# A change to a kernel

A Trainium2 kernel in raw Bass. Each change is traced through the code before it is run; then its result is given, and at the end why.

## The inputs

From the reference program:

~~~python
kernel_name = 'mk_adaln_d1_jaxref_r8_2f5bc7'
~~~

The reference program's inputs, by name, type and shape:

~~~text
L0_attn_x: float32 [16, 256, 128]
L0_attn_W_DQ: float32 [128, 32]
L0_attn_W_UQ: float32 [32, 128]
L0_attn_W_QR: float32 [32, 64]
L0_attn_W_DKV: float32 [128, 32]
L0_attn_W_UK: float32 [32, 128]
L0_attn_W_UV: float32 [32, 128]
L0_attn_W_KR: float32 [128, 4]
L0_attn_W_O: float32 [128, 128]
L0_ffn_norm_weight: float32 [128]
L0_ffn_router_weight: float32 [8, 128]
L0_ffn_gate_up_weight: float32 [8, 704, 128]
L0_ffn_down_weight: float32 [8, 128, 352]
L0_ffn_residual_alpha: float32 []
L0_c: float32 [16, 128]
L0_wmod: float32 [128, 768]
~~~

## The kernel

This version passes the check below. Parts that the changes do not touch are left out, as marked.

~~~python
import math
import numpy as np
import concourse.bass as bass
from concourse import mybir
from contextlib import ExitStack
B, S, D = 16, 256, 128
P = 128
T = S // P
H, DH, DR, DL = 16, 8, 4, 32
DQK = DH + DR
E, HID = 8, 352
HW = 3 * P
NT = B * T
NTOK = B * S
SG = 8
STATS_AFTER = {-1: 1, 0: 2, 1: 3}
LN_EPS, RMS_EPS = 1e-5, 1e-6
SCALE = 1.0 / math.sqrt(DQK)
E_HI = float(np.exp(np.float32(80.0) * np.float32(SCALE)))
E_LO = float(np.exp(np.float32(-80.0) * np.float32(SCALE)))
RG = 4
NQ = H // RG
ROWS = DH + 4 * DR
GROUP = 32
RR = H * DR + 3 * DR
STAGES = (-3, -2, -1, 0, 1, 2, 3)
VW = 32
HALF = 16
QBLK = NTOK // P + 1
QROWS = QBLK * P
DUMMY = E * QBLK
NBLK = (2 * NTOK) // P + E - 1
EARLY = 12
FIRST = 37
assert FIRST <= (EARLY * 2 * S - E * (P - 1)) // P
PAYW = D + 3
PADID = 1 << 20
C_ID, C_UT, C_ONE, C_MASK, C_TRIG = 0, 128, 256, 384, 512
C_IOTA = C_TRIG + 2 * S
C_BASE0 = C_IOTA + E
C_IDS = C_BASE0 + E
C_BLK = C_IDS + 4 * B
C_PAD = C_BLK + 1
CW = C_PAD + PAYW
W_DQ, W_DKV, W_UQR = 0, 128, 256
W_UKV = W_UQR + H * (DH + DR)
W_KR = W_UKV + 2 * H * DH
W_O = W_KR + 3 * DR
W_R = W_O + D
W_NW = W_R + E
W_AL = W_NW + 1
W_CT = W_AL + 1
WW = W_CT + B
F_Q, F_R = 0, 128
F_K = F_R + RR
F_V = F_K + 128
FW = F_V + 128
def adaln_kernel(nc, x, consts, wsmall, wmod, gup, down, out):
    fp32, bf16 = mybir.dt.float32, mybir.dt.bfloat16
    i32, u32 = mybir.dt.int32, mybir.dt.uint32
    ALU, ACT, AX = mybir.AluOpType, mybir.ActivationFunctionType, mybir.AxisListType
    queue = nc.dram_tensor("queue", [(DUMMY + 1) * P, PAYW], fp32).ap()
    ydram = nc.dram_tensor("ydram", [2 * NTOK, D], fp32).ap()
    qdram = nc.dram_tensor("qdram", [2, ROWS, RG, NQ, S], fp32).ap()
    kdram = nc.dram_tensor("kdram", [2, ROWS, RG, NQ, S], fp32).ap()
    modrow = nc.dram_tensor("modrow", [B, 4 * D], fp32).ap()
    ctx = ExitStack()
    with ctx:
        def sb(name, shape, dt=fp32):
            return ctx.enter_context(nc.sbuf_tensor(name, shape, dt))
        def sem(name):
            return ctx.enter_context(nc.semaphore(name))
# ... lines 73 to 95 left out
        alpha = sb("alpha", [P, 1])
        bc = sb("bc", [P, 2, 3 * D])
        xn = sb("xn", [P, T * D])
        hT = sb("hT", [P, 2, S])
        cont = sb("cont", [P, 2, 2, S])
        rope = sb("rope", [RR, 2, 2, S])
        stq = sb("stq", [P, 2, NQ, S])
        stk = sb("stk", [P, 2, NQ, S])
        va = sb("va", [P, 2, T, H * VW])
        pt = sb("pt", [P, NQ, RG, 2 * S])
        ot = sb("ot", [P, 2, S])
        rden = sb("rden", [P, T * H])
        at = sb("at", [P, T, H * DH])
        aTs = sb("aTs", [P, S])
        wog = sb("wog", [P, D])
# ... lines 111 to 137 left out
        SC = ctx.enter_context(nc.psum_tensor("SC", [P, RG, 512], fp32))
        OB, FA, FB, BK = (ctx.enter_context(nc.psum_tensor(n, [P, 512], fp32)) for n in ("OB", "FA", "FB", "BK"))
        ident = cst[:, C_ID:C_ID + P]
        names = """cst_in x_in0 x_in ws_in wm_in w_in bc_in0 bc_in1 modrow_out dummy_out
            z_va z_half bf_ready fold_done fold_ready st6_ready shift1_ready mv1_ready rstd1_ready
            sil_ready mod_done modt_ready
            mod_step mrow_ready sign_ready stat_step base_init
            xn_ready xT_done hT_ready cont_done rope_done v_done cont_ready rope_ready v_ready stq0 stq1 stk0 stk1
            sc_done exp_done clip_done pv_done o_ready ot_done rden_ready norm_done at_done ats_ready wog_ready
            wo_done x2_ready st2_ready mv2_ready ve2_ready rstd2_ready t1_ready h2_ready h2t_done h2ts_ready
            ss_ready ve3_ready rstd3_ready pl_ready root3_ready cols_ready own_ready lg_done lg_ready mx_ready mi_ready
            oh_ready tot_ready dif_ready ex_ready rank_done pos_ready bank_free pd_ready w_ready
            den_ready q_out k_out dest_ready c0_ready id_ready scat0 scat1""".split()
        s = {n: sem(n) for n in names}
        stq_in, stk_in = [s["stq0"], s["stq1"]], [s["stk0"], s["stk1"]]
        bc_in, scat = [s["bc_in0"], s["bc_in1"]], [s["scat0"], s["scat1"]]
        DMA = 16
        def need(eng, sm, value):
            if isinstance(value, int) and value <= 0:
                return
            eng.wait_ge(sm, value)
        def apart(eng):
            eng.wait_ge(s["cst_in"], DMA)
        def schedule(emit):
            for i in range(-3, B):
                emit(i, *[0 <= i - behind < B for behind in STAGES])
        def batches(i):
            return [i - behind for behind in STAGES]
        def par(b):
            return b % 2
        def half(b):
            return b // 2
        def xtile(b, t=0, n=T):
            return slice((b * T + t) * D, (b * T + t + n) * D)
        def col(b):
            return slice(b, b + 1)
        NE1 = E - 1
        XBUF = 12
        DEEP = 3
# ... lines 177 to 193 left out
        ysb = sb("ysb", [P, XBUF, D])
        gba = stq[:, :, :, :].rearrange("p a j n -> p (a j n)").rearrange("p (b d) -> p b d", d=D)
        NCH = 8
        TCH = NT // NCH
        ybuf = [pt[:, 2 * n:2 * n + 2, :, :].rearrange("p j i c -> p (j i c)") for n in range(2)]
        GUB, XP, YP = (SC[:, 0:2, :], SC[:, 2:4, :]), FA, OB
        names2 = """table_step table_ready pad_ready padded z_wgu wgu_ready gba_in xt_done xts_ready gu_done
            sg_ready hid_ready y_done y_ready yin0 yin1 yin2 yin3 yin4 yin5 yin6 yin7
            sum1 sum2 sum3 out_done""".split()
        s.update({n: sem(n) for n in names2})
        xb_in = [sem(f"xb_in{n}") for n in range(XBUF)]
        yscat = [sem(f"yscat{n}") for n in range(XBUF)]
        def slot(b):
            return b % XBUF
        def uses(b):
            return b // XBUF
        REGS = 4
        def listed(b, kind):
            j, part = (b, 0) if b < FIRST else (b - FIRST, 1)
            return bi[j:j + 1, part, kind:kind + 1]
        def expert_registers(eng):
            experts = [eng.alloc_register(f"expert{n}") for n in range(REGS)]
            def load(b):
                if b >= NBLK:
                    return
                if b in (0, FIRST):
                    need(eng, s["table_ready"], 1 + (b == FIRST))
                eng.reg_load([experts[b % REGS]], listed(b, 0))
            def expert(b):
                return nc.snap(experts[b % REGS]).with_bounds(min_val=0, max_val=E - 1)
            return load, expert
        block = ctx.enter_context(nc.Block())
        @block.sync
        def _(sp):
            xv = x.rearrange("b (t p) d -> p (b t) d", p=P)
            xs = xall[:, :].rearrange("p (n d) -> p n d", d=D)
            sp.dma_start(xs[:, 0:8, :], xv[:, 0:8, :]).then_inc(s["x_in0"], DMA)
            sp.dma_start(ws[:, :], wsmall).then_inc(s["ws_in"], DMA)
            sp.dma_start(wm[:, :], wmod).then_inc(s["wm_in"], DMA)
            sp.dma_start(cst[:, :], consts).then_inc(s["cst_in"], DMA)
            for n in range(1, 4):
                sp.dma_start(xs[:, 8 * n:8 * n + 8, :], xv[:, 8 * n:8 * n + 8, :]).then_inc(s["x_in"], DMA)
            sp.wait_ge(s["mrow_ready"], 1)
            sp.dma_start(modrow, mrow[:, :]).then_inc(s["modrow_out"], DMA)
            sp.wait_ge(s["cst_in"], DMA)
            sp.dma_start(queue[DUMMY * P:(DUMMY + 1) * P, :], cst[:, C_PAD:C_PAD + PAYW]).then_inc(s["dummy_out"], DMA)
            sp.wait_ge(s["modrow_out"], DMA)
            def load_bc(a):
                apart(sp)
                need(sp, s["h2_ready"], a - 1)
                src = modrow[col(a), 0:3 * D].to_broadcast([P, 3 * D])
                sp.dma_start(bc[:, par(a), :], src).then_inc(bc_in[par(a)], DMA)
            def section(dram, f, first, rows):
                return dram[par(f)][first:first + rows].rearrange("r i j n -> (r i j) n")
            def keys_out(f):
                need(sp, s["cont_ready"], f + 1)
                need(sp, stk_in[par(f)], half(f) * (DMA * RG))
                sp.dma_start(section(kdram, f, 0, DH), cont[:, par(f), 1, :]).then_inc(s["k_out"], DMA)
                need(sp, s["rope_ready"], f + 1)
                for c in range(2):
                    rows = kdram[par(f)][DH + 2 * DR * c:DH + 2 * DR * (c + 1)].rearrange("r i j n -> r (i j) n")
                    src = rope[H * DR + DR * c:H * DR + DR * c + 2 * DR, par(f), c:c + 1, :]
                    sp.dma_start(rows, src.to_broadcast([2 * DR, H, S])).then_inc(s["k_out"], DMA)
            def queries_out(f):
                need(sp, stq_in[par(f)], half(f) * (DMA * RG))
                sp.dma_start(section(qdram, f, 0, DH), cont[:, par(f), 0, :]).then_inc(s["q_out"], DMA)
                for n in range(2):
                    rows = section(qdram, f, DH + 2 * DR * n, 2 * DR).rearrange("(c p) n -> p c n", c=2)
                    sp.dma_start(rows, rope[0:H * DR, par(f), :, :]).then_inc(s["q_out"], DMA)
            def stack(dram, dst, arrived, written, f):
                need(sp, s[written], 3 * DMA * (f + 1))
                need(sp, s["sc_done"], NQ * f - NQ)
                for i in range(RG):
                    sp.dma_start(dst[GROUP * i:GROUP * i + ROWS, par(f), :, :], dram[par(f)][:, i])\
                      .then_inc(arrived[par(f)], DMA)
            def emit(i, pre, front, vproj, attn, back, norm, route):
                g, f, v, a, r, u, q = batches(i)
                if vproj:
                    stack(kdram, stk, stk_in, "k_out", v)
                    stack(qdram, stq, stq_in, "q_out", v)
                if front:
                    keys_out(f)
                if attn and a < B - 1:
                    load_bc(a)
                if front:
                    queries_out(f)
                if i == B - 2:
                    sp.dma_start(gu[:, :], gup).then_inc(s["w_in"], DMA)
                    sp.dma_start(dn[:, :], down).then_inc(s["w_in"], DMA)
            schedule(emit)
            def load(b):
                _, rows = nc.values_load_multi_w_load_instructions(
                    listed(b, 1), engines=[mybir.EngineType.SP], min_val=0, max_val=DUMMY * P)
                need(sp, yscat[slot(b)], uses(b) * DMA)
                sp.dma_start(xb[:, slot(b), :], queue[bass.ds(rows[0], P), :]).then_inc(xb_in[slot(b)], DMA)
            def pad(e):
                _, rows = nc.values_load_multi_w_load_instructions(
                    padi[0:1, e:e + 1], engines=[mybir.EngineType.SP], min_val=0, max_val=DUMMY * P - P)
                sp.dma_start(queue[bass.ds(rows[0], P), :], cst[:, C_PAD:C_PAD + PAYW]).then_inc(s["padded"], DMA)
            def queues_begun():
                sp.wait_ge(scat[0], EARLY // 2 * 4 * DMA)
                sp.wait_ge(scat[1], EARLY // 2 * 4 * DMA)
            def queues_written():
                sp.wait_ge(scat[0], B // 2 * 4 * DMA)
                sp.wait_ge(scat[1], B // 2 * 4 * DMA)
                sp.wait_ge(s["dummy_out"], DMA)
                sp.wait_ge(s["padded"], E * DMA)
            sp.wait_ge(s["table_ready"], 1)
            queues_begun()
            for b in range(3):
                load(b)
            load_bc(B - 1)
            for b in range(3, 22):
                load(b)
            sp.wait_ge(s["pad_ready"], 1)
            for e in range(E):
                load(22 + e)
                pad(e)
            for b in range(22 + E, FIRST):
                load(b)
            sp.wait_ge(s["sc_done"], NQ * B)
            gb_rows = modrow[:, 3 * D:4 * D].rearrange("(o b) d -> o b d", o=1)
            sp.dma_start(gba[:, :, :], gb_rows.to_broadcast([P, B, D])).then_inc(s["gba_in"], DMA)
            sp.wait_ge(s["table_ready"], 2)
            queues_written()
# ... lines 319 to 335 left out
        def _(pe):
# ... lines 337 to 342 left out
            pe.wait_ge(s["cst_in"], DMA)
            def fold():
                pe.wait_ge(s["ws_in"], DMA)
                mm(FA[:, 0:F_K - 3 * DR], ws[0:DL, W_DQ:W_DQ + P], ws[0:DL, W_UQR:W_UKV], start=True, stop=True)
                mm(FB[:, 0:2 * H * DH], ws[0:DL, W_DKV:W_DKV + P], ws[0:DL, W_UKV:W_KR], start=True, stop=True)\
                    .then_inc(s["fold_done"], 1)
            fold()
            def scores(a, j):
                if j == 0:
                    need(pe, stq_in[par(a)], (half(a) + 1) * (DMA * RG))
                    need(pe, stk_in[par(a)], (half(a) + 1) * (DMA * RG))
                need(pe, s["exp_done"], NQ * a + j)
                for kt in range(T):
                    for i in range(RG):
                        at_ = slice(GROUP * i, GROUP * i + ROWS)
                        last = mm(SC[:, i, kt * S:S + kt * P], stk[at_, par(a), j, kt * P:(kt + 1) * P],
                                  stq[at_, par(a), j, kt * P:S], start=True, stop=True)
                last.then_inc(s["sc_done"], 1)
            def modulation_left():
                pe.wait_ge(s["modt_ready"], 1)
                pe.wait_ge(s["mrow_ready"], 1)
                pe.wait_ge(s["bf_ready"], 2)
            def values(a, j):
                need(pe, s["clip_done"], NQ * a + (j + 1))
                if j == 0:
                    need(pe, s["v_ready"], a + 1)
# ... lines 369 to 372 left out
                for kt in range(T):
                    for i in range(RG):
                        n = hf * (H // 2) + g * RG + i
                        last = mm(OB[VW * i:VW * i + VW, g * S + kt * P:(g + 1) * S],
                                  va[:, par(a), kt, n * VW:(n + 1) * VW], pt[:, j, i, kt * S:S + kt * P],
                                  start=(kt == 0 and hf == 0), stop=(kt == 1 and hf == 1))
                last.then_inc(s["pv_done"], 1)
            def ranks(q):
                need(pe, s["tot_ready"], q + 1)
                R = FB[:, 0:3 * E]
                mm(R[:, 0:E], ut_bf[:, :], tot[:, 0:E], start=True, stop=True)
                mm(R[:, E:2 * E], ut_bf[:, :], tot[:, E:2 * E], start=True, stop=False)
                mm(R[:, E:2 * E], one_bf[:, :], tot[:, 0:E], start=False, stop=True)
                mm(R[:, 2 * E:3 * E], one_bf[:, :], tot[:, 0:E], start=True, stop=False)
                mm(R[:, 2 * E:3 * E], one_bf[:, :], tot[:, E:2 * E], start=False, stop=True)\
                    .then_inc(s["rank_done"], 1)
            def outputs_back(r):
                need(pe, s["o_ready"], r + 1)
                need(pe, s["x2_ready"], r)
                for t in range(T):
                    for n in range(2):
                        last = nc.tensor.transpose(BK[:, (2 * t + n) * P:(2 * t + n + 1) * P],
                                                   ot[:, n, t * P:(t + 1) * P], ident)
                last.then_inc(s["ot_done"], 1)
            def normed_across(u, bank):
                need(pe, s["h2_ready"], u + 1)
                need(pe, s["h2ts_ready"], u)
                for t in range(T):
                    last = nc.tensor.transpose(bank[:, t * P:(t + 1) * P], h2[:, t, :], ident)
                last.then_inc(s["h2t_done"], 1)
            def attended_across(r):
                need(pe, s["norm_done"], r + 1)
                for t in range(T):
                    last = nc.tensor.transpose(BK[:, t * P:(t + 1) * P], at[:, t, :], ident)
                last.then_inc(s["at_done"], 1)
            def logits(u):
                need(pe, s["h2ts_ready"], u + 1)
                for t in range(T):
                    last = mm(FB[:, t * E:(t + 1) * E], h2Ts[:, t * P:(t + 1) * P],
                              ws[:, W_R:W_R + E], start=True, stop=True)
                last.then_inc(s["lg_done"], 1)
            def project(r):
                need(pe, s["ats_ready"], r + 1)
                need(pe, s["wog_ready"], r + 1)
                for t in range(T):
                    last = mm(BK[:, S + t * D:S + (t + 1) * D], aTs[:, t * P:(t + 1) * P], wog[:, :],
                              start=True, stop=True)
                last.then_inc(s["wo_done"], 1)
            def across(b):
                need(pe, xb_in[slot(b)], (uses(b) + 1) * DMA)
                need(pe, s["xts_ready"], b)
                if b == 0:
                    need(pe, s["h2ts_ready"], B - 2)
                nc.tensor.transpose(XP[:, 0:P], xb[:, slot(b), 0:D], ident).then_inc(s["xt_done"], 1)
            def emit(i, pre, front, vproj, attn, back, norm, route):
                g, f, v, a, r, u, q = batches(i)
                if front:
                    if i == -2:
                        pe.wait_ge(s["fold_ready"], 1)
                    need(pe, s["xn_ready"], f + 1)
                    need(pe, s["cont_ready"], f)
                    need(pe, s["h2ts_ready"], q + 1)
                    for t in range(T):
# ... lines 436 to 474 left out
                if norm:
                    if front:
                        need(pe, s["cont_ready"], f + 1)
                    normed_across(u, FA)
                if attn:
                    values(a, 0)
                if back:
                    attended_across(r)
                if attn:
                    scores(a, 3)
                if norm:
                    if vproj:
                        need(pe, s["v_ready"], v + 1)
                    else:
                        need(pe, s["bank_free"], q + 1)
                    logits(u)
                if back:
                    project(r)
                if attn:
                    values(a, 1)
            schedule(emit)
            load_expert, expert = expert_registers(pe)
            def gate_up(b):
                need(pe, s["wgu_ready"], b + 1)
                need(pe, s["xts_ready"], b + 1)
                need(pe, s["hid_ready"], b - 1)
                if b == 0:
                    need(pe, s["exp_done"], NQ * B)
                for n in range(2):
                    for c in range(3):
                        last = mm(GUB[b % 2][:, n, c * P:(c + 1) * P], wgu[:, b % 2, n, c * P:(c + 1) * P],
                                  xTs[:, b % DEEP, :], start=True, stop=True)
                last.then_inc(s["gu_done"], 1)
            def down_(b):
                need(pe, s["hid_ready"], b + 1)
                need(pe, s["y_ready"], b)
                if b == 0:
                    need(pe, s["o_ready"], B)
                e = expert(b)
                for n in range(3):
                    last = mm(YP[:, 0:D], hidT[:, b % DEEP, n * P:(n + 1) * P],
                              dn[:, bass.ds(e * (3 * D) + n * D, D)], start=(n == 0), stop=(n == 2))
                last.then_inc(s["y_done"], 1)
# ... lines 518 to 549 left out
                if n + 3 < NBLK:
                    across(n + 3)
                if n >= 1:
                    down_(n - 1)
                last_batches(n)
                load_expert(n + 2)
        @block.scalar
        def _(act):
            af = nc.scalar.activation
            act.wait_ge(s["ws_in"], DMA)
            af(scT[:, :], ws[:, W_CT:W_CT + B], ACT.Silu).then_inc(s["sil_ready"], 1)
            def exps(a, j):
                need(act, s["sc_done"], NQ * a + (j + 1))
                need(act, s["pv_done"], NQ * a + (j - 3))
                af(pt[:, j, :, 0:S + P], SC[:, :, 0:S + P], ACT.Exp, scale=SCALE).then_inc(s["exp_done"], 1)
            def copy_out(r):
                need(act, s["pv_done"], NQ * r + NQ)
                need(act, s["ot_done"], r)
                af(ot[:, :, :].rearrange("p g n -> p (g n)"), OB[:, :], ACT.Copy).then_inc(s["o_ready"], 1)
            def normalise(g):
                groups = {0: 1, SG // T: 2, SG // T + 2: NT // SG}
                if g in groups:
                    act.wait_ge(s["shift1_ready"], groups[g])
                need(act, s["xT_done"], g)
                for t in range(T):
                    cols = slice(g * T + t, g * T + t + 1)
                    last = af(xn[:, t * D:(t + 1) * D], xall[:, xtile(g, t, 1)], ACT.Identity,
                              scale=rstd1[:, cols], bias=shift1[:, cols])
                last.then_inc(s["xn_ready"], 1)
            def odds(q):
                need(act, s["dif_ready"], q + 1)
                af(ex[:, par(q), :], dif[:, par(q), :], ACT.Exp).then_inc(s["ex_ready"], 1)
            def squares(u):
                need(act, s["h2_ready"], u + 1)
                need(act, s["ve3_ready"], u)
                for t in range(T):
                    need(act, s["ss_ready"], 2 * u + t)
                    af(sqj[:, :], h2[:, t, :], ACT.Square, scale=D ** -0.5, accum_out=ss[:, t:t + 1])\
                        .then_inc(s["ss_ready"], 1)
            def normed_in(u, bank):
                need(act, s["h2t_done"], u + 1)
                need(act, s["lg_done"], u)
                af(h2Ts[:, :], bank[:, 0:S], ACT.Copy).then_inc(s["h2ts_ready"], 1)
            def attended_in(r):
                need(act, s["at_done"], r + 1)
                need(act, s["wo_done"], r)
                af(aTs[:, :], BK[:, 0:S], ACT.Copy).then_inc(s["ats_ready"], 1)
            def queue_rows(u):
                need(act, s["rstd3_ready"], u + 1)
                need(act, scat[par(u)], half(u) * (DMA * 4))
                for t in range(T):
                    last = af(pl[:, par(u), t, :, 0:D], h2[:, t:t + 1, :].to_broadcast([P, 2, D]), ACT.Copy,
                              scale=rstd3[:, t:t + 1])
                last.then_inc(s["pl_ready"], 1)
            load_expert, expert = expert_registers(act)
            def scaled(b):
                need(act, s["gu_done"], b - 1)
                af(wgu[:, b % 2, :, 0:HID],
                   gu[:, bass.ds(expert(b) * (2 * HID), 2 * HID)].rearrange("p (n h) -> p n h", n=2), ACT.Copy,
                   scale=ws[:, W_NW:W_NW + 1]).then_inc(s["wgu_ready"], 1)
            def gates(b):
                need(act, s["gu_done"], b + 1)
                need(act, s["hid_ready"], b - 1)
                af(sg[:, b % 2, :], GUB[b % 2][:, 0, 0:HW], ACT.Silu).then_inc(s["sg_ready"], 1)
            def emit(i, pre, front, vproj, attn, back, norm, route):
                g, f, v, a, r, u, q = batches(i)
                if front:
                    if i == -2:
                        act.wait_ge(s["modt_ready"], 1)
                    need(act, s["xT_done"], f + 1)
                    need(act, s["v_done"], f - 1)
                    af(hT[:, par(f), :], FA[:, 0:S], ACT.Identity, scale=ca1T[:, col(f)], bias=saT[:, col(f)])\
                        .then_inc(s["hT_ready"], 1)
                if attn:
                    exps(a, 0)
                if pre:
                    normalise(g)
                if back:
                    copy_out(r)
                if attn:
                    exps(a, 1)
                if front:
                    need(act, s["cont_done"], f + 1)
                    need(act, s["q_out"], 3 * DMA * (f - 1))
                    need(act, s["k_out"], 3 * DMA * (f - 1))
                    af(cont[:, par(f), :, :].rearrange("p c n -> p (c n)"), FA[:, :], ACT.Copy)\
                        .then_inc(s["cont_ready"], 1)
                if route:
                    odds(q)
                if norm:
                    squares(u)
                if attn:
                    exps(a, 2)
                if vproj:
                    if i == -1:
                        act.wait_ge(s["z_va"], 2)
                    need(act, s["v_done"], v + 1)
                    need(act, s["pv_done"], NQ * v - NQ)
                    for hf in range(2):
                        cols = slice(hf * (H // 2) * VW, (hf + 1) * (H // 2) * VW)
                        dst = va[:, par(v), :, cols].rearrange("p t (h w) -> p t h w", w=VW)
                        last = af(dst[:, :, :, hf * HALF:hf * HALF + DH],
                                  FB[:, 0:S].rearrange("p (t f h v) -> p t f h v", t=T, f=2, v=DH)[:, :, hf], ACT.Copy)
                    last.then_inc(s["v_ready"], 1)
                if norm:
                    normed_in(u, FA)
                if a == B - 1:
                    act.wait_ge(s["w_in"], 2 * DMA)
                    act.wait_ge(s["z_wgu"], 1)
                    load_expert(0)
                    load_expert(1)
                    scaled(0)
                if back:
                    attended_in(r)
                if a == B - 1:
                    scaled(1)
                if attn:
                    exps(a, 3)
                if norm:
                    queue_rows(u)
# ... lines 670 to 695 left out
        def _(dve):
            V = nc.vector
# ... lines 698 to 723 left out
            dve.wait_ge(s["fold_done"], 1)
            cp(wf[:, F_Q:F_K - 3 * DR], FA[:, 0:F_K - 3 * DR])
            cp(wf[:, F_K - 3 * DR:F_K], ws[:, W_KR:W_KR + 3 * DR])
            cp(wf[:, F_K:FW], FB[:, 0:2 * H * DH])
            ts(ws[:, W_R:W_R + E], ws[:, W_R:W_R + E], ws[:, W_NW:W_NW + 1], None, ALU.mult)\
                .then_inc(s["fold_ready"], 1)
# ... lines 730 to 738 left out
            for src, dst in ((0, 0), (3, 3)):
# ... lines 740 to 747 left out
                stt(out=mrow[:, dst * D:(dst + 1) * D], in0=mabs[:, :], scalar=0.5, in1=msgn[:, :],
                    op0=ALU.max, op1=ALU.mult).then_inc(s["mod_step" if dst == 0 else "mrow_ready"], 1)
                step += 3
            def clip(a, j):
                need(dve, s["exp_done"], NQ * a + (j + 1))
                diag = pt[:, j, :, :].rearrange("p i (n c) -> p (i n) c", c=2 * P)[:, :, 0:P]
                mask = cst[:, C_MASK:C_MASK + P].rearrange("p (o c) -> p o c", o=1).to_broadcast([P, 2 * RG, P])
                stt(out=diag, in0=diag, scalar=E_LO, in1=mask, op0=ALU.max, op1=ALU.min)
                off = pt[:, j, :, P:2 * P]
                ts(off, off, E_LO, E_HI, ALU.max, ALU.min).then_inc(s["clip_done"], 1)
            def residual(u):
                need(dve, s["ve2_ready"], u)
                need(dve, s["wo_done"], u + 1)
                tt(xall[:, xtile(u)], BK[:, S:S + T * D], xall[:, xtile(u)], ALU.add).then_inc(s["x2_ready"], 1)
            def second_stats(u):
                need(dve, s["x2_ready"], u + 1)
                for t in range(T):
                    last = V.bn_stats(st2[:, t, :], xall[:, xtile(u, t, 1)])
                last.then_inc(s["st2_ready"], 1)
                need(dve, s["st2_ready"], u + 1)
                for t in range(T):
                    last = V.bn_aggr(mv2[:, t, :], st2[:, t, :])
                last.then_inc(s["mv2_ready"], 1)
            def centre(u):
                need(dve, s["mv2_ready"], u + 1)
                need(dve, bc_in[par(u)], (half(u) + 1) * DMA)
                for t in range(T):
                    last = stt(out=t1[:, t, :], in0=xall[:, xtile(u, t, 1)], scalar=mv2[:, t, 0:1],
                               in1=bc[:, par(u), D:2 * D], op0=ALU.subtract, op1=ALU.mult)
                last.then_inc(s["t1_ready"], 1)
            def modulate(u):
                need(dve, s["t1_ready"], u + 1)
                need(dve, s["rstd2_ready"], u + 1)
                need(dve, s["pl_ready"], u)
                for t in range(T):
                    last = stt(out=h2[:, t, :], in0=t1[:, t, :], scalar=rstd2[:, t:t + 1],
                               in1=bc[:, par(u), 2 * D:3 * D], op0=ALU.mult, op1=ALU.add)
                last.then_inc(s["h2_ready"], 1)
            def choose(u):
                need(dve, s["lg_done"], u + 1)
# ... lines 788 to 805 left out
            def places(q):
                need(dve, s["rank_done"], q + 1)
                rank = FB[:, 0:3 * E]
                tt(pos[:, :, :], rank[:, 0:T * E].rearrange("p (t e) -> p t e", e=E),
                   base[:, :].rearrange("p (o e) -> p o e", o=1).to_broadcast([P, T, E]), ALU.add)\
                    .then_inc(s["pos_ready"], 1)
            def counts(q):
                need(dve, s["pos_ready"], q + 1)
                tt(base[:, :], FB[:, 2 * E:3 * E], base[:, :], ALU.add).then_inc(s["bank_free"], 1)
            def margins(q):
                need(dve, s["ex_ready"], q - 1)
                need(dve, s["rstd3_ready"], q + 1)
                need(dve, s["mx_ready"], q + 1)
                for t in range(T):
                    last = stt(out=dif[:, par(q), t:t + 1], in0=mx[:, t, 1:2], scalar=mx[:, t, 0:1],
                               in1=rstd3[:, t:t + 1], op0=ALU.subtract, op1=ALU.mult)
                last.then_inc(s["dif_ready"], 1)
            def own_places(q):
                need(dve, s["oh_ready"], q + 1)
                tt(pd[:, :, :, :], oh[:, par(q), :, :, :],
                   pos[:, :, :].rearrange("p t (o e) -> p t o e", o=1).to_broadcast([P, T, 2, E]), ALU.mult)\
                    .then_inc(s["pd_ready"], 1)
            heads = BK[:, :].rearrange("p (m w) -> p m w", w=HALF)
            def sums(r):
                need(dve, s["ot_done"], r + 1)
                need(dve, s["at_done"], r)
                V.reciprocal(rden[:, :], heads[:, :, DH]).then_inc(s["rden_ready"], 1)
            def attended(r):
                need(dve, s["rden_ready"], r + 1)
                tt(at[:, :, :].rearrange("p t (m w) -> p (t m) w", w=DH), heads[:, :, 0:DH],
                   rden[:, :].rearrange("p (m o) -> p m o", o=1).to_broadcast([P, T * H, DH]), ALU.mult)\
                    .then_inc(s["norm_done"], 1)
            def shares(q):
                need(dve, s["ex_ready"], q + 1)
                ts(den[:, :], ex[:, par(q), :], 1.0, None, ALU.add).then_inc(s["den_ready"], 1)
            def weights(q):
                need(dve, s["cols_ready"], q)
                need(dve, s["den_ready"], q + 1)
                V.reciprocal(wts[:, :, 0], den[:, :]).then_inc(s["c0_ready"], 1)
                need(dve, s["pd_ready"], q + 1)
                need(dve, scat[par(q)], half(q) * (DMA * 4))
                with nc.allow_low_precision(reason="whole numbers of rows, written as integers"):
                    V.tensor_reduce(dest[:, par(q), :], pd[:, :, :, :].rearrange("p t k e -> p (t k) e"),
                                    AX.X, ALU.add).then_inc(s["dest_ready"], 1)
                need(dve, s["c0_ready"], q + 1)
                tt(wts[:, :, 1], ex[:, par(q), :], wts[:, :, 0], ALU.mult)\
                    .then_inc(s["w_ready"], 1)
            steps = [0]
            def chain(ins):
                steps[0] += 1
                ins.then_inc(s["table_step"], 1)
                dve.wait_ge(s["table_step"], steps[0])
            J = cst[:, C_BLK:C_BLK + 1]
            def block_ends():
                chain(V.tensor_tensor_scan(bend[:, :], cst[:, C_ONE:C_ONE + E], nbf[:, :], 0.0, ALU.mult, ALU.add))
                chain(ts(wrow[:, :], nbf[:, :], -1.0, float(QBLK), ALU.mult, ALU.add))
            def block_experts():
                chain(ts(ge[:, :], bend[:, :], J, None, ALU.is_le))
                chain(V.tensor_reduce(bf_[:, 0:1], ge[:, 0:NE1], AX.X, ALU.add))
            def block_rows():
                chain(tt(gw[:, :], ge[:, 0:NE1], wrow[:, 0:NE1], ALU.mult))
                chain(V.tensor_reduce(bf_[:, 1:2], gw[:, :], AX.X, ALU.add))
            def first_counts():
                dve.wait_ge(s["bank_free"], EARLY)
                chain(tt(cnti[:, :], base[:, :], cst[:, C_BASE0:C_BASE0 + E], ALU.subtract))
            def first_blocks():
                chain(ts(cnti[:, :], cnti[:, :], P.bit_length() - 1, None, ALU.arith_shift_right))
                chain(cp(nbf[:, :], cnti[:, :]))
            def first_table():
                cp(bi[:, 0, 0:1], bf_[:, 0:1])
                ts(bi[:, 0, 1:2], bf_[:, 1:2], J, float(P), ALU.add, ALU.mult).then_inc(s["table_ready"], 1)
            def first_done():
                chain(ts(ends[:, :], bend[:, :], float(FIRST), None, ALU.min))
                cp(done[:, 0:1], ends[:, 0:1])
                chain(tt(done[:, 1:E], ends[:, 1:E], ends[:, 0:NE1], ALU.subtract))
            def left_counts():
                chain(ts(cnti[:, :], cnt[:, :], float(P - 1), None, ALU.add))
                chain(ts(cnti[:, :], cnti[:, :], P.bit_length() - 1, None, ALU.arith_shift_right))
            def left_blocks():
                chain(cp(nbf[:, :], cnti[:, :]))
                chain(tt(nbf[:, :], nbf[:, :], done[:, :], ALU.subtract))
            def left_weights():
                chain(tt(ends[:, 0:NE1], done[:, 1:E], done[:, 0:NE1], ALU.subtract))
                chain(tt(wrow[:, 0:NE1], wrow[:, 0:NE1], ends[:, 0:NE1], ALU.add))
            def left_rows():
                chain(ts(bf_[:, 1:2], bf_[:, 1:2], done[:, 0:1], J, ALU.add, ALU.add))
                chain(ts(bf_[:, 2:3], bf_[:, 1:2], -1.0, float(DUMMY), ALU.mult, ALU.add))
            def left_table():
                chain(stt(out=bf_[:, 3:4], in0=bf_[:, 2:3], scalar=ge[:, NE1:E], in1=bf_[:, 1:2],
                          op0=ALU.mult, op1=ALU.add))
                cp(bi[:, 1, 0:1], bf_[:, 0:1])
                ts(bi[:, 1, 1:2], bf_[:, 3:4], float(P), None, ALU.mult).then_inc(s["table_ready"], 1)
            def taken(b):
                need(dve, s["xt_done"], b + 1)
                need(dve, s["gu_done"], b - DEEP + 1)
                cp(xTs[:, b % DEEP, :], XP[:, 0:P]).then_inc(s["xts_ready"], 1)
                need(dve, yscat[slot(b)], uses(b) * DMA)
                ts(ysb[:, slot(b), :], xb[:, slot(b), 0:D], xb[:, slot(b), D + 2:D + 3], None, ALU.mult)\
                    .then_inc(s["own_ready"], 1)
            def emit(i, pre, front, vproj, attn, back, norm, route):
                g, f, v, a, r, u, q = batches(i)
                if norm:
                    residual(u)
                if back:
                    clip(r, 3)
                if norm:
                    second_stats(u)
                if route:
                    places(q)
                if norm:
                    centre(u)
                if route:
                    counts(q)
                if attn:
                    clip(a, 0)
                if q == EARLY - 1:
                    first_counts()
                if norm:
                    modulate(u)
                if route:
                    margins(q)
                if front:
                    need(dve, s["rope_done"], f + 1)
                    need(dve, s["q_out"], 3 * DMA * (f - 1))
                    need(dve, s["k_out"], 3 * DMA * (f - 1))
                    tt(rope[:, par(f), :, :], FB[0:RR, 0:S].rearrange("p (o n) -> p o n", o=1).to_broadcast([RR, 2, S]),
                       cst[0:RR, C_TRIG:C_TRIG + 2 * S].rearrange("p (c n) -> p c n", c=2), ALU.mult)\
                        .then_inc(s["rope_ready"], 1)
                if q == EARLY - 1:
                    first_blocks()
                if route:
                    own_places(q)
                if back:
                    sums(r)
                if q == EARLY - 1:
                    block_ends()
                if route:
                    shares(q)
                if back:
                    attended(r)
                if q == EARLY - 1:
                    block_experts()
                if route:
                    weights(q)
                if attn:
                    clip(a, 1)
                if q == EARLY - 1:
                    block_rows()
                if attn:
                    clip(a, 2)
                if q == EARLY - 1:
                    first_table()
                if norm:
                    choose(u)
                if i in STATS_AFTER:
                    dve.wait_ge(s["x_in"], 3 * DMA)
                    stats(STATS_AFTER[i])
            schedule(emit)
            def hidden(b):
                need(dve, s["sg_ready"], b + 1)
                need(dve, s["y_done"], b - DEEP + 1)
                tt(hidT[:, b % DEEP, :], sg[:, b % 2, :], GUB[b % 2][:, 1, 0:HW], ALU.mult).then_inc(s["hid_ready"], 1)
            def weighted(b):
                need(dve, s["y_done"], b + 1)
                need(dve, s["own_ready"], b + 1)
                stt(out=ysb[:, slot(b), :], in0=YP[:, 0:D], scalar=xb[:, slot(b), D:D + 1],
                    in1=ysb[:, slot(b), :], op0=ALU.mult, op1=ALU.add).then_inc(s["y_ready"], 1)
# ... lines 973 to 1059 left out
        def _(pool):
            G = nc.gpsimd
# ... lines 1062 to 1066 left out
            def finish_stats(m):
                grp = slice(m * SG, (m + 1) * SG)
                pool.wait_ge(s["mv1_ready"], m + 1)
                G.tensor_tensor(rstd1[:, grp], var1[:, grp], mhalf[:, 0:SG], ALU.pow).then_inc(s["rstd1_ready"], 1)
                pool.wait_ge(s["rstd1_ready"], m + 1)
                G.tensor_tensor(shift1[:, grp], nmean1[:, grp], rstd1[:, grp], ALU.mult)\
                    .then_inc(s["shift1_ready"], 1)
# ... lines 1074 to 1083 left out
            def second_root(u):
                need(pool, s["mv2_ready"], u + 1)
                G.tensor_tensor(ve2[:, :], mv2[:, :, 1], epst[:, 0:T], ALU.add).then_inc(s["ve2_ready"], 1)
                need(pool, s["ve2_ready"], u + 1)
                need(pool, s["h2_ready"], u)
                G.tensor_tensor(rstd2[:, :], ve2[:, :], mhalf[:, 0:T], ALU.pow).then_inc(s["rstd2_ready"], 1)
            def gated_projection(r):
                need(pool, bc_in[par(r)], (half(r) + 1) * DMA)
                need(pool, s["wo_done"], r)
                G.tensor_tensor(wog[:, :], ws[:, W_O:W_O + D], bc[:, par(r), 0:D], ALU.mult)\
                    .then_inc(s["wog_ready"], 1)
            def result_rows(q):
                need(pool, s["pl_ready"], q + 1)
                ids = cst[:, C_IDS + 2 * T * q:C_IDS + 2 * T * (q + 1)]
                G.tensor_copy(pl[:, par(q), :, :, D + 1].bitcast(i32),
                              ids.bitcast(i32).rearrange("p (t k) -> p t k", k=2)).then_inc(s["id_ready"], 1)
            def third_root(u):
                need(pool, s["ss_ready"], 2 * u + 2)
# ... lines 1102 to 1112 left out
            def shares_of(q):
                need(pool, s["w_ready"], q + 1)
                need(pool, s["root3_ready"], q + 1)
                G.tensor_tensor(pl[:, par(q), :, :, D], wts[:, :, :],
                                alpha[:, :].rearrange("p (t k) -> p t k", t=1).to_broadcast([P, T, 2]), ALU.mult)
                own = root3[:, par(q), :].rearrange("p (t k) -> p t k", k=1).to_broadcast([P, T, 2])
                G.tensor_tensor(pl[:, par(q), :, :, D + 2], wts[:, :, :], own, ALU.mult)\
                    .then_inc(s["cols_ready"], 1)
            def send(q, n):
                if n == 0:
                    shares_of(q)
                    need(pool, s["dest_ready"], q + 1)
                    need(pool, s["id_ready"], q + 1)
                    need(pool, s["cols_ready"], q + 1)
                G.indirect_dma_start(queue, bass.IndirectOffsetOnAxis(dest[:, par(q), n:n + 1], 0),
                                     pl[:, par(q), n // 2, n % 2, :], None).then_inc(scat[par(q)], DMA)
            def emit(i, pre, front, vproj, attn, back, norm, route):
                g, f, v, a, r, u, q = batches(i)
                sent = 0 <= q - 1
                if norm:
                    second_root(u)
                if sent:
                    send(q - 1, 2)
                if back:
                    gated_projection(r)
                if sent:
                    send(q - 1, 3)
                if route:
                    result_rows(q)
                if norm:
                    third_root(u)
                if route:
                    send(q, 0)
                    send(q, 1)
                if i in STATS_AFTER:
                    finish_stats(STATS_AFTER[i])
# ... lines 1149 to 1151 left out
            def results_out(b):
                need(pool, s["y_ready"], b + 1)
                pool.reg_add(bound, below, 1)
                G.indirect_dma_start(ydram, bass.IndirectOffsetOnAxis(xb[:, slot(b), D + 1:D + 2].bitcast(u32), 0),
                                     ysb[:, slot(b), :], None, bounds_check=bound, oob_is_err=False)\
                 .then_inc(yscat[slot(b)], DMA)
            def odds(q):
                need(pool, s["dif_ready"], q + 1)
                G.tensor_tensor(ex[:, par(q), :], ebase[:, :], dif[:, par(q), :], ALU.pow).then_inc(s["ex_ready"], 1)
            def roots(n):
                if n == 2:
                    third_root(14)
                if n == 5:
                    second_root(15)
                if n == 9:
                    third_root(15)
# ... lines 1168 to 1219 left out
def host_layout(a):
    w = np.zeros((P, WW), np.float32)
    def grouped(m, rows):
        return m.reshape(DL, NQ, RG, rows).transpose(0, 3, 2, 1).reshape(DL, H * rows)
    w[0:DL, W_DQ:W_DQ + D] = a["L0_attn_W_DQ"].T
# ... lines 1225 to 1241 left out
def kernel(**inputs):
# ... lines 1243 to 1249 left out
    args = [nc.dram_tensor(n, v.shape, mybir.dt.float32, kind="ExternalInput").ap() for n, v in arrays.items()]
    out = nc.dram_tensor("out", (B, S, D), mybir.dt.float32, kind="ExternalOutput").ap()
# ... lines 1252 to 1255 left out
~~~

## The check

Each version is built for the chip and then run in the instruction-level simulator with its race detector on. The run must end, and the outputs must be finite and agree with the reference within bounds. A version can fail by a data race, a semaphore race, a deadlock, NaN or inf, wrong values, a read of memory that it has not written, or a refusal by the build. The simulator fills memory that was never written with NaN and refuses most reads of bytes that still belong to an earlier tile.

## Change 1, to the kernel above

~~~diff
--- before.py
+++ after.py
@@ -147,7 +147,7 @@
             wo_done x2_ready st2_ready mv2_ready ve2_ready rstd2_ready t1_ready h2_ready h2t_done h2ts_ready
             ss_ready ve3_ready rstd3_ready pl_ready root3_ready cols_ready own_ready lg_done lg_ready mx_ready mi_ready
             oh_ready tot_ready dif_ready ex_ready rank_done pos_ready bank_free pd_ready w_ready
-            den_ready q_out k_out dest_ready c0_ready id_ready scat0 scat1""".split()
+            den_ready q_out q_out0 stq_first k_out dest_ready c0_ready id_ready scat0 scat1""".split()
         s = {n: sem(n) for n in names}
         stq_in, stk_in = [s["stq0"], s["stq1"]], [s["stk0"], s["stk1"]]
         bc_in, scat = [s["bc_in0"], s["bc_in1"]], [s["scat0"], s["scat1"]]
@@ -222,6 +222,36 @@
             def expert(b):
                 return nc.snap(experts[b % REGS]).with_bounds(min_val=0, max_val=E - 1)
             return load, expert
+        def queries_written(f):
+            return (s["q_out0"], 3 * DMA) if f == 0 else (s["q_out"], 3 * DMA * f)
+        def queries_arrived(a):
+            if a == 0:
+                return s["stq_first"], DMA * RG
+            return stq_in[par(a)], (half(a) + par(a)) * (DMA * RG)
+        def section(dram, f, first, rows):
+            return dram[par(f)][first:first + rows].rearrange("r i j n -> (r i j) n")
+        def keys_out(eng, f):
+            need(eng, s["cont_ready"], f + 1)
+            need(eng, stk_in[par(f)], half(f) * (DMA * RG))
+            eng.dma_start(section(kdram, f, 0, DH), cont[:, par(f), 1, :]).then_inc(s["k_out"], DMA)
+            need(eng, s["rope_ready"], f + 1)
+            for c in range(2):
+                rows = kdram[par(f)][DH + 2 * DR * c:DH + 2 * DR * (c + 1)].rearrange("r i j n -> r (i j) n")
+                src = rope[H * DR + DR * c:H * DR + DR * c + 2 * DR, par(f), c:c + 1, :]
+                eng.dma_start(rows, src.to_broadcast([2 * DR, H, S])).then_inc(s["k_out"], DMA)
+        def queries_out(eng, f):
+            if f >= 2:
+                need(eng, *queries_arrived(f - 2))
+            eng.dma_start(section(qdram, f, 0, DH), cont[:, par(f), 0, :]).then_inc(s["q_out" if f else "q_out0"], DMA)
+            for n in range(2):
+                rows = section(qdram, f, DH + 2 * DR * n, 2 * DR).rearrange("(c p) n -> p c n", c=2)
+                eng.dma_start(rows, rope[0:H * DR, par(f), :, :]).then_inc(s["q_out" if f else "q_out0"], DMA)
+        def stack(eng, dram, dst, arrived, written, f):
+            eng.wait_ge(*written)
+            need(eng, s["sc_done"], NQ * f - NQ)
+            for i in range(RG):
+                eng.dma_start(dst[GROUP * i:GROUP * i + ROWS, par(f), :, :], dram[par(f)][:, i])\
+                   .then_inc(arrived, DMA)
         block = ctx.enter_context(nc.Block())
         @block.sync
         def _(sp):
@@ -237,46 +267,16 @@
             sp.dma_start(modrow, mrow[:, :]).then_inc(s["modrow_out"], DMA)
             sp.wait_ge(s["cst_in"], DMA)
             sp.dma_start(queue[DUMMY * P:(DUMMY + 1) * P, :], cst[:, C_PAD:C_PAD + PAYW]).then_inc(s["dummy_out"], DMA)
-            sp.wait_ge(s["modrow_out"], DMA)
-            def load_bc(a):
-                apart(sp)
-                need(sp, s["h2_ready"], a - 1)
-                src = modrow[col(a), 0:3 * D].to_broadcast([P, 3 * D])
-                sp.dma_start(bc[:, par(a), :], src).then_inc(bc_in[par(a)], DMA)
-            def section(dram, f, first, rows):
-                return dram[par(f)][first:first + rows].rearrange("r i j n -> (r i j) n")
-            def keys_out(f):
-                need(sp, s["cont_ready"], f + 1)
-                need(sp, stk_in[par(f)], half(f) * (DMA * RG))
-                sp.dma_start(section(kdram, f, 0, DH), cont[:, par(f), 1, :]).then_inc(s["k_out"], DMA)
-                need(sp, s["rope_ready"], f + 1)
-                for c in range(2):
-                    rows = kdram[par(f)][DH + 2 * DR * c:DH + 2 * DR * (c + 1)].rearrange("r i j n -> r (i j) n")
-                    src = rope[H * DR + DR * c:H * DR + DR * c + 2 * DR, par(f), c:c + 1, :]
-                    sp.dma_start(rows, src.to_broadcast([2 * DR, H, S])).then_inc(s["k_out"], DMA)
-            def queries_out(f):
-                need(sp, stq_in[par(f)], half(f) * (DMA * RG))
-                sp.dma_start(section(qdram, f, 0, DH), cont[:, par(f), 0, :]).then_inc(s["q_out"], DMA)
-                for n in range(2):
-                    rows = section(qdram, f, DH + 2 * DR * n, 2 * DR).rearrange("(c p) n -> p c n", c=2)
-                    sp.dma_start(rows, rope[0:H * DR, par(f), :, :]).then_inc(s["q_out"], DMA)
-            def stack(dram, dst, arrived, written, f):
-                need(sp, s[written], 3 * DMA * (f + 1))
-                need(sp, s["sc_done"], NQ * f - NQ)
-                for i in range(RG):
-                    sp.dma_start(dst[GROUP * i:GROUP * i + ROWS, par(f), :, :], dram[par(f)][:, i])\
-                      .then_inc(arrived[par(f)], DMA)
             def emit(i, pre, front, vproj, attn, back, norm, route):
                 g, f, v, a, r, u, q = batches(i)
                 if vproj:
-                    stack(kdram, stk, stk_in, "k_out", v)
-                    stack(qdram, stq, stq_in, "q_out", v)
+                    stack(sp, kdram, stk, stk_in[par(v)], (s["k_out"], 3 * DMA * (v + 1)), v)
+                    if v > 0:
+                        stack(sp, qdram, stq, stq_in[par(v)], queries_written(v), v)
                 if front:
-                    keys_out(f)
-                if attn and a < B - 1:
-                    load_bc(a)
-                if front:
-                    queries_out(f)
+                    keys_out(sp, f)
+                    if f > 0:
+                        queries_out(sp, f)
                 if i == B - 2:
                     sp.dma_start(gu[:, :], gup).then_inc(s["w_in"], DMA)
                     sp.dma_start(dn[:, :], down).then_inc(s["w_in"], DMA)
@@ -302,7 +302,6 @@
             queues_begun()
             for b in range(3):
                 load(b)
-            load_bc(B - 1)
             for b in range(3, 22):
                 load(b)
             sp.wait_ge(s["pad_ready"], 1)
@@ -349,7 +348,7 @@
             fold()
             def scores(a, j):
                 if j == 0:
-                    need(pe, stq_in[par(a)], (half(a) + 1) * (DMA * RG))
+                    need(pe, *queries_arrived(a))
                     need(pe, stk_in[par(a)], (half(a) + 1) * (DMA * RG))
                 need(pe, s["exp_done"], NQ * a + j)
                 for kt in range(T):
@@ -556,6 +555,14 @@
         @block.scalar
         def _(act):
             af = nc.scalar.activation
+            def load_bc(a):
+                if a == 0:
+                    apart(act)
+                    act.wait_ge(s["modrow_out"], DMA)
+                need(act, s["h2_ready"], a - 1)
+                need(act, s["wog_ready"], a - 1)
+                src = modrow[col(a), 0:3 * D].to_broadcast([P, 3 * D])
+                act.dma_start(bc[:, par(a), :], src).then_inc(bc_in[par(a)], DMA)
             act.wait_ge(s["ws_in"], DMA)
             af(scT[:, :], ws[:, W_CT:W_CT + B], ACT.Silu).then_inc(s["sil_ready"], 1)
             def exps(a, j):
@@ -630,14 +637,21 @@
                     exps(a, 1)
                 if front:
                     need(act, s["cont_done"], f + 1)
-                    need(act, s["q_out"], 3 * DMA * (f - 1))
+                    if f >= 2:
+                        need(act, *queries_written(f - 2))
                     need(act, s["k_out"], 3 * DMA * (f - 1))
                     af(cont[:, par(f), :, :].rearrange("p c n -> p (c n)"), FA[:, :], ACT.Copy)\
                         .then_inc(s["cont_ready"], 1)
+                if f == 0:
+                    act.wait_ge(s["cont_ready"], 1)
+                    act.wait_ge(s["rope_ready"], 1)
+                    queries_out(act, f)
                 if route:
                     odds(q)
                 if norm:
                     squares(u)
+                if attn:
+                    load_bc(a)
                 if attn:
                     exps(a, 2)
                 if vproj:
@@ -651,6 +665,8 @@
                         last = af(dst[:, :, :, hf * HALF:hf * HALF + DH],
                                   FB[:, 0:S].rearrange("p (t f h v) -> p t f h v", t=T, f=2, v=DH)[:, :, hf], ACT.Copy)
                     last.then_inc(s["v_ready"], 1)
+                if v == 0:
+                    stack(act, qdram, stq, s["stq_first"], queries_written(v), v)
                 if norm:
                     normed_in(u, FA)
                 if a == B - 1:
@@ -926,7 +942,8 @@
                     margins(q)
                 if front:
                     need(dve, s["rope_done"], f + 1)
-                    need(dve, s["q_out"], 3 * DMA * (f - 1))
+                    if f >= 2:
+                        need(dve, *queries_written(f - 2))
                     need(dve, s["k_out"], 3 * DMA * (f - 1))
                     tt(rope[:, par(f), :, :], FB[0:RR, 0:S].rearrange("p (o n) -> p o n", o=1).to_broadcast([RR, 2, S]),
                        cst[0:RR, C_TRIG:C_TRIG + 2 * S].rearrange("p (c n) -> p c n", c=2), ALU.mult)\
~~~

### Trace

1. The diff, hunk by hunk.
 - Names: adds semaphores `q_out0` and `stq_first`.
 - Shared helpers: `section`, `keys_out`, `queries_out` and `stack` move outside the block, and the last three take an engine; `queries_written` and `queries_arrived` are new. `queries_out` has no `cont_ready` or `rope_ready` wait of its own, as before.
 - SP: loses `wait_ge(s["modrow_out"], DMA)`, `load_bc`, the query write for f=0 and the query stack for v=0.
 - SP tail: loses `load_bc(B - 1)`.
 - PE `scores`: waits on `queries_arrived(a)`.
 - ACT: gains `load_bc` (DMA into `bc[:, par(a)]`), the query write for f=0 and the `stq` stack for v=0. Its `cont` write waits on `queries_written(f - 2)`.
 - DVE: the `rope` write waits on the same.

2. Stage numbers. `STAGES` gives g=i+3, f=i+2, v=i+1, a=i, r=i-1, u=i-2, q=i-3, for i from -3 to 15. So `if f == 0` fires at i=-2 only and `if v == 0` at i=-1 only. `attn` is true for i=0..15, giving sixteen bc loads on ACT. SP used to issue fifteen in the loop and one in the tail, so the total is unchanged.

3. Values of `q_out`. f=0 adds 3 × 16 = 48 to `q_out0`. f=1 brings `q_out` to 48, f=2 to 96, f=15 to 720. `queries_written(f)` returns 48·f: 48, 96, 720. They agree. Can increments of f+1 help meet a wait for f? SP issues `queries_out(f+1)` at the iteration where v=f, after `stack(..., queries_written(v), v)` has waited for f in full. For v=0 SP skips that wait, yet `queries_out(1)` counts on `q_out` and batch 0 on `q_out0`, so they cannot mix. `queries_out(2)` comes at i=0 after stack(1) waited for 48. No ambiguous count.

4. Values of `stq0` and `stq1`. Each stack adds 4 × 16 = 64. `stq_first` gets batch 0. Even batches 2, 4, 14 bring `stq0` to 64, 128, 448; `(half(a) + par(a)) * 64` gives 64, 128, 448. Odd batches 1, 3, 15 bring `stq1` to 64, 128, 512; the formula gives (0+1), (1+1), (7+1) times 64. They agree. Stack(v) waits `sc_done` 4v-4, so the scores of v-2, and PE's arrival wait before them, are past before the same semaphore rises again.

5. Batch 0's query write on ACT. `queries_out(act, 0)` reads `cont[:, 0, 0]` and `rope[0:64, 0]`. The lines before it are `act.wait_ge(s["cont_ready"], 1)` and `act.wait_ge(s["rope_ready"], 1)`. The first waits for ACT's own copy and the second for DVE's product. The stack at i=-1 waits `q_out0` ≥ 48, all three DMAs in full, before reading `qdram[0]`. The different queue does not matter, because the completion semaphore is what orders DMAs, as the Trainium skill's DMA page says. Does the overwrite of those bytes wait? ACT's `cont` write for f=2 and DVE's `rope` write for f=2 both wait `q_out0` ≥ 48. SP's `queries_out(2)` into `qdram[0]` waits `stq_first` ≥ 64. All three reuses are covered.

6. SP's `queries_out(f)` for f>0 follows `keys_out(sp, f)` directly, which waits `cont_ready` f+1 and `rope_ready` f+1. Removing the `load_bc` between them loses nothing, since its `h2_ready` wait guarded bc only. For f≥2 the qdram reuse waits for arrival of f-2, equal to the old threshold.

7. Can the new ACT waits close a cycle? At i=-2 ACT holds at `rope_ready` 1. DVE produces it in i=-2 after `rope_done` 1, and its printed preamble waits do not need later ACT work. The PE lines producing `rope_done` are left out; DVE consumes it in the same iteration. By then ACT has already issued `hT` and the `cont` copy, and no route, norm or attn work exists at i=-2. At i=-1 ACT waits `q_out0`, whose DMAs it issued itself. SP, before its loop, needs `mrow_ready`, written by DVE before `schedule(emit)`. SP at i=-1 needs `cont_ready` 2, which ACT issues earlier in its body than the `v == 0` stack. SP at i=0 needs `stq_first`, issued by ACT at i=-1. The order always runs forward, so no printed cycle appears.

8. `load_bc(a)` on ACT writes `bc[:, par(a)]`, last used by batch a-2. Readers are `centre(a-2)` and `modulate(a-2)` on DVE and `gated_projection(a-2)` on Pool. `need(act, s["h2_ready"], a - 1)` covers both DVE reads, because `modulate` waits `t1_ready` from `centre`. `need(act, s["wog_ready"], a - 1)` covers Pool. At a=2: one modulate and one gated projection. At a=15: 14 and 14, that is batches 0..13, so batch 13 is covered.
 Does it stall? At iteration i=a, `squares(u)` just before waits `h2_ready` u+1 = a-1, the same value, and `wog_ready` a-1 precedes it through `project` and `residual`.
 `bc_in`: batch 15 waits for 8 × 16, and the odd loads 1,3,…,15 number eight. A load's 16 cannot satisfy a reader of batch a-2, since those readers had passed their waits.

9. The removed `modrow_out` wait. ACT has it at a=0, ahead of the first modrow read, and later ACT loads follow in its program order. SP still reads modrow: `gb_rows = modrow[:, 3 * D:4 * D]` in the `gba` load, with no direct wait. Is this a DRAM race? The `gba` load follows `sp.wait_ge(s["sc_done"], NQ * B)`. ACT waits `modrow_out`, then issues `exps(0, 2)`, raising `exp_done` to 3. PE's `scores(0, 3)` waits `exp_done` 3 and then raises `sc_done`. `sc_done` ≥ 64 needs that increment, so a chain of waits reaches from the modrow write to the gba read.

10. The `cst_in` wait in `apart` remains on SP from earlier, before the dummy write. ACT takes its own at a=0. The pad DMAs reading cst stay ordered.

11. `gba` aliases `stq`. Batch 0's stack now comes from ACT, but PE's `scores(0, 0)` waits `stq_first` 64, and `sc_done` 64 follows all scores. The overwrite is ordered after both the stack and its readers.

12. Legality. The new DMAs are plain fp32 copies without cast, issued from ACT, which the Trainium skill's DMA page allows as HWDGE. Access patterns equal SP's earlier ones. Two more semaphores join about 150, below the 256 on the core, of which some are reserved. `load_bc` is defined in `_(act)` before use; `need`, `par`, `half`, `stq_in` and `DMA` exist before the helpers. No printed use of the old SP helpers survives.

13. Weighing. The riskiest removal is SP's `modrow_out` wait with `gba` still reading modrow; the `exp_done`/`sc_done` chain closes it. The riskiest new access is ACT's f=0 traffic through `qdram[0]`, closed by `q_out0` and `stq_first`. Residual doubt lies in the left-out PE front lines. The forecast is that the version passes.

Verdict before the run: it passes the check (chance of passing: 88 in 100).

### Result

The version passed the check. It also gave the right result on a Trainium2 chip.

## Why change 1 passed

A near version failed with a semaphore race:

~~~text
SemaphoreRace: SP (I-78) increments semaphore 182:q_out from 48 to 64 and is not ordered after Activation (I-6319)'s wait for it >= 48, which can be met by Activation (I-6304) (incremented it to 16), Activation (I-6305) (incremented it to 32), Activation (I-6306) (incremented it to 48) and also by Activation (I-6305) (incremented it to 32), Activation (I-6306) (incremented it to 48) and this update: on hardware the wait may pass after either.
~~~

From that version to this one (the hunks that bear on the fault; 3 others are left out):

~~~diff
--- before.py
+++ after.py
@@ -148,5 +148,5 @@
             ss_ready ve3_ready rstd3_ready pl_ready root3_ready cols_ready own_ready lg_done lg_ready mx_ready mi_ready
             oh_ready tot_ready dif_ready ex_ready rank_done pos_ready bank_free pd_ready w_ready
-            den_ready q_out k_out dest_ready c0_ready id_ready scat0 scat1""".split()
+            den_ready q_out q_out0 stq_first k_out dest_ready c0_ready id_ready scat0 scat1""".split()
         s = {n: sem(n) for n in names}
         stq_in, stk_in = [s["stq0"], s["stq1"]], [s["stk0"], s["stk1"]]
@@ -223,4 +223,10 @@
                 return nc.snap(experts[b % REGS]).with_bounds(min_val=0, max_val=E - 1)
             return load, expert
+        def queries_written(f):
+            return (s["q_out0"], 3 * DMA) if f == 0 else (s["q_out"], 3 * DMA * f)
+        def queries_arrived(a):
+            if a == 0:
+                return s["stq_first"], DMA * RG
+            return stq_in[par(a)], (half(a) + par(a)) * (DMA * RG)
         def section(dram, f, first, rows):
             return dram[par(f)][first:first + rows].rearrange("r i j n -> (r i j) n")
@@ -235,15 +241,16 @@
                 eng.dma_start(rows, src.to_broadcast([2 * DR, H, S])).then_inc(s["k_out"], DMA)
         def queries_out(eng, f):
-            need(eng, stq_in[par(f)], half(f) * (DMA * RG))
-            eng.dma_start(section(qdram, f, 0, DH), cont[:, par(f), 0, :]).then_inc(s["q_out"], DMA)
+            if f >= 2:
+                need(eng, *queries_arrived(f - 2))
+            eng.dma_start(section(qdram, f, 0, DH), cont[:, par(f), 0, :]).then_inc(s["q_out" if f else "q_out0"], DMA)
             for n in range(2):
                 rows = section(qdram, f, DH + 2 * DR * n, 2 * DR).rearrange("(c p) n -> p c n", c=2)
-                eng.dma_start(rows, rope[0:H * DR, par(f), :, :]).then_inc(s["q_out"], DMA)
+                eng.dma_start(rows, rope[0:H * DR, par(f), :, :]).then_inc(s["q_out" if f else "q_out0"], DMA)
         def stack(eng, dram, dst, arrived, written, f):
-            need(eng, s[written], 3 * DMA * (f + 1))
+            eng.wait_ge(*written)
             need(eng, s["sc_done"], NQ * f - NQ)
             for i in range(RG):
                 eng.dma_start(dst[GROUP * i:GROUP * i + ROWS, par(f), :, :], dram[par(f)][:, i])\
-                  .then_inc(arrived[par(f)], DMA)
+                   .then_inc(arrived, DMA)
         block = ctx.enter_context(nc.Block())
         @block.sync
@@ -631,5 +638,6 @@
                 if front:
                     need(act, s["cont_done"], f + 1)
-                    need(act, s["q_out"], 3 * DMA * (f - 1))
+                    if f >= 2:
+                        need(act, *queries_written(f - 2))
                     need(act, s["k_out"], 3 * DMA * (f - 1))
                     af(cont[:, par(f), :, :].rearrange("p c n -> p (c n)"), FA[:, :], ACT.Copy)\
@@ -659,5 +667,5 @@
                     last.then_inc(s["v_ready"], 1)
                 if v == 0:
-                    stack(act, qdram, stq, stq_in, "q_out", v)
+                    stack(act, qdram, stq, s["stq_first"], queries_written(v), v)
                 if norm:
                     normed_in(u, FA)
~~~

Batch 0's query rows now leave from ACT while every later batch's leave from SP, so two queues that no wait orders could feed one count. In the near version both used `q_out`. ACT's wait for 48 is likely the one opening `stack` at `v == 0`, though the near form of its `cont` wait for f=2 also asked for 48. The message says SP's I-78 could replace I-6304 in the count: 16 from SP plus I-6305 and I-6306 also makes 48. `stack` could then read `qdram[0]` before the first write had landed.

In this version `queries_out` increments `"q_out" if f else "q_out0"`, and `queries_written(0)` waits `q_out0` for 3 × 16 = 48, which only batch 0's three DMAs can supply. `q_out` then comes from SP alone. For f ≥ 1, SP issues batch f+1's writes only after `stack` for batch f has waited for 48·f.

The message supplies the rule: a wait must not be reachable by different sets of increments when nothing orders the increment that can replace another after the wait or after the increments that the wait counts. The Trainium skill's DMA page describes the same hazard for two DMAs in flight on one semaphore.

`stq_first` separates ACT's batch 0 stack from SP's later even batches in the same way. No printed run isolates that half (not run).

The trace in hindsight. The forecast was right. Step 3 decided it: `q_out0` takes 48 from batch 0 alone, and `q_out` runs 48, 96, up to 720 from SP. Step 4's arrival counts (448 at batch 14, 512 at batch 15) recount correctly.

Step 6 is false in "equal to the old threshold": for f=4 the old wait was 128 on `stq0`, the new one is (1 + 0) × 64 = 64, because batch 0 moved to `stq_first`. It still means arrival of batch 2.

Step 12's "about 150" is false for the printed names: they give 139 before the change and 141 after.

Step 7 rested on left-out PE lines for `rope_done`; the run's end settles that doubt. Step 9's chain for the `gba` read fits the clean race check.

To carry over. When one batch's DMAs move to another engine's queue, list every semaphore they increment. For each wait, ask whether a DMA issued by the other engine can replace a missing increment; if nothing orders that DMA after the wait or after the increments that the wait counts, either add a wait that orders it or give the moved batch its own semaphore and recount the remaining thresholds.
